# A change to a kernel

A Trainium2 kernel in raw Bass. Each change is traced through the code before it is run; then its result is given, and at the end why.

## The inputs

From the reference program:

~~~python
kernel_name = 'mk_sandwich_d2_jaxref_r8_255d4e'
~~~

The reference program's inputs, by name, type and shape:

~~~text
L0_attn_hidden_states: float32 [2, 1024, 256]
L0_attn_slope_rate: float32 [16, 1, 1]
L0_attn_w_qkv: float32 [6144, 256]
L0_attn_w_gate: float32 [2048, 256]
L0_attn_w_out: float32 [256, 2048]
L0_attn_norm_w: float32 [2048]
L0_ffn_gate_w: float32 [16, 256]
L0_ffn_w_gate_up: float32 [16, 256, 352]
L0_ffn_w_down: float32 [16, 176, 256]
L0_ffn_shared_gate_up: float32 [256, 704]
L0_ffn_shared_down: float32 [352, 256]
L1_attn_Wq: float32 [256, 256]
L1_attn_bq: float32 [256]
L1_attn_Wk: float32 [256, 32]
L1_attn_bk: float32 [32]
L1_attn_Wv: float32 [256, 32]
L1_attn_bv: float32 [32]
L1_attn_Wo: float32 [256, 256]
L1_attn_bo: float32 [256]
L1_ffn_w_gate_up: float32 [2048, 256]
L1_ffn_w_down: float32 [256, 1024]
~~~

## The kernel

This version passes the check below. Parts that the changes do not touch are left out, as marked.

~~~python
import math
import numpy as np
import concourse.bass as bass
from concourse import mybir
from concourse.alu_op_type import AluOpType as ALU
from contextlib import ExitStack
F32 = mybir.dt.float32
F32R = mybir.dt.float32r
BF16 = mybir.dt.bfloat16
I32 = mybir.dt.int32
ACT = mybir.ActivationFunctionType
AX = mybir.AxisListType
P = 128
BATCH, SEQ, HID = 2, 1024, 256
TOK = BATCH * SEQ
TT = TOK // P
KT = HID // P
SEG = 512
SEGS = TOK // SEG
TPS = SEG // P
# ... lines 21 to 25 left out
def three_passes(nc, out, lhs, rhs, first=True, last=True, skip=False):
    (lh, ll), (rh, rl) = lhs, rhs
    nc.tensor.matmul(out, lh, rh, start=first, stop=False, skip_group_check=skip)
    nc.tensor.matmul(out, lh, rl, start=False, stop=False, skip_group_check=skip)
    return nc.tensor.matmul(out, ll, rh, start=False, stop=last, skip_group_check=skip)
# ... lines 31 to 60 left out
    def banks(self, n, first=0):
        return [self.stack.enter_context(self.nc.psum_tensor(f"{self.name}_bank{i}", [P, SEG], F32)) for i in range(n)]
    def sem(self, name):
        self.sems.append(self.stack.enter_context(self.nc.semaphore(f"{self.name}_{name}")))
        return self.sems[-1]
class Chain:
    def __init__(self, eng, sem, base=0):
        self.eng, self.sem, self.base, self.n = eng, sem, base, 0
# ... lines 69 to 71 left out
    def link(self, ins):
        self.step(ins)
        self.wait()
# ... lines 75 to 78 left out
        self.keep = keep
        self.slopes, self.neg, self.cols = c.sb("slopes", [P, NH]), c.sb("neg", [P, NH]), c.sb("cols", [P, 1])
# ... lines 81 to 116 left out
class Norms:
    ROUNDS = SEGS + 2
    def __init__(self, c, keep, tag, y, banks, z_all=None, pool_from=SEGS + 1):
        self.pool_from, self.added, self.z_y_ready = pool_from, c.sem(f"{tag}_added"), c.sem(f"{tag}_z_y")
        self.keep, self.y, self.banks, self.z_all = keep, y, banks, z_all
# ... lines 122 to 126 left out
        self.spread_ready, self.root_ready, self.affine_ready, self.z_x_ready, self.turned, self.high, self.low = (
            c.sem(f"{tag}_{n}") for n in ("spread", "root", "affine", "z_x", "turned", "high", "low"))
        self.first = 0 if y is not None else 1
# ... lines 130 to 135 left out
    def dve_round(self, dve, chain, r, y_wait=None, split=True):
        n = r - self.first
        if r <= SEGS:
# ... lines 139 to 141 left out
            columns = []
# ... lines 143 to 210 left out
class AttentionOutput:
    def __init__(self, c, keep, y):
        self.keep, self.y = keep, y
        keep.more = c.sb("more", [P, 2048])
        keep.expert_down = c.row[0:IH, :].rearrange("p (e n f) -> p e n f", e=NE, n=2)
# ... lines 216 to 219 left out
    def columns(self, g):
        return slice(g * TPS, (g + 1) * TPS)
    def pe_sums(self, pe, g, banks):
        pe.wait_ge(self.ones_ready, 1)
        for j in range(TPS):
            toks = slice((g * TPS + j) * P, (g * TPS + j + 1) * P)
# ... lines 226 to 254 left out
def linear_attention(nc, keep, x, slope, w_pairs, wout_pairs, norm_w, output, after):
    with Scope(nc, "lin") as c:
        raw = c.sb("raw", [P, KT, 1024])
        w_hi, w_lo = c.sb("w_hi", [P, KT, 1024], F32R), c.sb("w_lo", [P, KT, 1024], F32R)
# ... lines 259 to 263 left out
        g_hi, g_lo = two("g_hi", F32R), two("g_lo", F32R)
# ... lines 265 to 268 left out
        bank = c.banks(8)
        sem = c.sem
        raw_in, raw_out_in, norm_sem = sem("raw_in"), sem("raw_out_in"), sem("norm_in")
        w_hi_done, w_lo_done, wo_done, wo_hi_done = sem("w_hi"), sem("w_lo"), sem("wo"), sem("wo_hi")
        q_mm, k_mm, v_mm, g_mm, t_mm, s_mm, d_mm, o_mm, w_mm = (sem(n + "_mm") for n in "qkvgtsdow")
        q_sb, k_sb, v_sb, th_sb, kd_sb, o_sb, sq_sb = (sem(n + "_sb") for n in ("q", "k", "v", "th", "kd", "o", "sq"))
        qd_sb, st_sb, state_sb, g_sb, acc_sb, squares_sb = (sem(n + "_sb") for n in ("qd", "st", "state", "g", "acc", "squares"))
        heads_sb, own, norms_own, zeroed = sem("heads"), sem("own"), sem("norms_own"), sem("zeroed")
        decays = Decays(c, keep)
        norms = Norms(c, keep, "norms", None, bank[2:4])
# ... lines 279 to 286 left out
        COL = {("q", 0): 0, ("k", 0): 1, ("q", 1): 2, ("k", 1): 3, ("g", 0): 4, ("g", 1): 5}
        def pe_pass(pe, hp, first, last_pass=False):
            def project(job, a, to, seg):
                cols = slice(COL[job, a] * P, (COL[job, a] + 1) * P)
                toks = slice(seg * SEG, (seg + 1) * SEG)
                for f in range(KT):
                    last = three_passes(nc, to[:], (w_hi[:, f, cols], w_lo[:, f, cols]),
                                        (keep.xT_hi[:, f, toks], keep.xT_lo[:, f, toks]), f == 0, f == KT - 1)
                return last
            pe.wait_ge(w_hi_done, 2 * hp + 2)
            pe.wait_ge(w_lo_done, 2 * hp + 2)
            for seg in range(SEGS):
# ... lines 299 to 316 left out
                for b in range(2):
                    if not (first and seg <= 1):
                        pe.wait_ge(acc_sb, 2 * t - 3 + b)
                    for j in range(2):
                        toks = slice(seg * SEG + (2 * b + j) * P, seg * SEG + (2 * b + j + 1) * P)
# ... lines 322 to 337 left out
                for a in range(2):
                    pe.wait_ge(q_sb, 2 * t + 2)
                    pe.wait_ge(k_sb, 2 * t + 2)
                    for j in range(TPS):
                        cols = slice(j * P, (j + 1) * P)
# ... lines 343 to 362 left out
                for a in range(2):
# ... lines 364 to 366 left out
                    for j in range(TPS):
                        cols = slice(j * P, (j + 1) * P)
# ... lines 369 to 453 left out
        def dve_pass(dve, hp, first, last, chain, norms_chain=None):
            for seg in range(SEGS):
# ... lines 456 to 468 left out
                for a in range(2):
                    dve.wait_ge(q_sb, 2 * t + 1 + a)
                    dve.tensor_tensor(C4(qd[:, a, :]), C4(q[:, a, :]), q_dec[:, a:a + 1, :].broadcast_to([P, TPS, P]),
                                      ALU.mult).then_inc(qd_sb, 1)
                for a in range(2):
                    dve.wait_ge(s_mm, 2 * t + 1 + a)
                    dve.tensor_tensor(C4(st[:, a, :]), C4(bank[2 + a][:]), mask[:, a:a + 1, :].broadcast_to([P, TPS, P]),
                                      ALU.mult).then_inc(st_sb, 1)
# ... lines 477 to 485 left out
                for a in range(2):
                    dve.wait_ge(d_mm, 2 * t + 1 + a)
                    for j in range(n_states(seg)):
# ... lines 489 to 492 left out
                        else:
                            dve.wait_ge(state_sb, states(t, seg, a, j) if j else states(t - 1, seg - 1, a, n_states(seg - 1)))
                            dve.scalar_tensor_tensor(new, state[:, a, j, :], c_dec[:, a:a + 1], grown, ALU.mult, ALU.add).then_inc(state_sb, 1)
# ... lines 496 to 589 left out
    keep.x = c.sb("x", [P, TT, HID])
    keep.xT_hi = c.sb("xT_hi", [P, KT, TOK], F32R)
    keep.xT_lo = c.sb("xT_lo", [P, KT, TOK], F32R)
    keep.ident = c.sb("ident", [P, P])
# ... lines 594 to 601 left out
class Affine:
    def __init__(self, c, tag, used):
# ... lines 604 to 607 left out
        self.used, self.power, self.powered = used, sb("power", [P, TPS]), c.sem(f"{tag}_powered")
# ... lines 609 to 617 left out
    def dve_quick_scale(self, dve, chain, g):
# ... lines 619 to 622 left out
        dve.scalar_tensor_tensor(self.shift[:], self.mean_var[:, :, 0], -1.0, self.scale[:], ALU.mult, ALU.mult).then_inc(self.ready, 1)
# ... lines 624 to 626 left out
    def scale_and_shift(self, eng, chain, g):
# ... lines 628 to 630 left out
        if g:
            eng.wait_ge(self.used, g)
        eng.wait_ge(self.powered, 1)
        chain.link(eng.tensor_tensor(self.scale[:], self.var[:], self.power[:], ALU.pow))
        eng.tensor_tensor(self.shift[:], self.t[:], self.scale[:], ALU.mult).then_inc(self.ready, 1)
class AddNorm:
    def __init__(self, c, keep, tag, y, z=None, added=None):
# ... lines 638 to 685 left out
        last = act.activation(z[:, j, :], tiles[:, j, :], ACT.Identity, scale=affine.scale[:, j:j + 1], bias=affine.shift[:, j:j + 1])
    return last
class TurnNorm:
    def __init__(self, c, keep, tag, z):
        self.keep, self.banks, self.z = keep, None, z
        self.z_ready, self.turned, self.high, self.low = (c.sem(f"{tag}_{n}") for n in ("z", "turned", "high", "low"))
# ... lines 692 to 699 left out
    def pe_turn(self, pe, g):
        pe.wait_ge(self.z_ready, g + 1)
        for k in range(KT):
            if g:
                pe.wait_ge(self.low, KT * (g - 1) + k + 1)
# ... lines 705 to 707 left out
    def act_high(self, act, g):
        for k in range(KT):
            act.wait_ge(self.turned, KT * g + k + 1)
            act.activation(self.keep.xT_hi[:, k, g * SEG:(g + 1) * SEG], self.banks[k][:], ACT.Copy).then_inc(self.high, 1)
    def dve_low(self, dve, g):
        for k in range(KT):
            dve.wait_ge(self.high, KT * g + k + 1)
            at = slice(g * SEG, (g + 1) * SEG)
            dve.tensor_tensor(self.keep.xT_lo[:, k, at], self.banks[k][:], self.keep.xT_hi[:, k, at].bitcast(F32),
                              ALU.subtract).then_inc(self.low, 1)
class Fetched:
    def __init__(self, c, widths, up, down):
        self.widths = widths
        self.raw = up.rearrange("p (k n) -> p k n", k=KT)
        self.raw_d = down.rearrange("p (j f) -> p j f", f=HID)
        self.up_in, self.down_in = c.sem("up_in"), c.sem("down_in")
    def load(self, sp, w_up, w_down):
        for f in range(KT):
            sp.dma_start(self.raw[:, f, :], w_up[f * P:(f + 1) * P, :]).then_inc(self.up_in, DMA)
        for j, w in enumerate(self.widths):
# ... lines 728 to 730 left out
class SwigluWeights:
    def __init__(self, c, widths, fetched=None):
        J, W = len(widths), sum(widths)
        n_up = KT * 2 * W
        if fetched is None:
            self.loaded = c.sb("loaded", [P, n_up + J * HID + LOADED_PAD])
            fetched = Fetched(c, widths, self.loaded[:, 0:n_up], self.loaded[:, n_up:n_up + J * HID])
        self.raw, self.raw_d, self.up_in, self.down_in, self.load = fetched.raw, fetched.raw_d, fetched.up_in, fetched.down_in, fetched.load
        self.w_lo, self.w_hi = c.sb("w_lo", [P, KT, 2 * W], F32R), c.sb("w_hi", [P, KT, 2 * W], F32R)
        self.d_lo, self.d_hi = c.sb("d_lo", [P, J, HID], F32R), c.sb("d_hi", [P, J, HID], F32R)
        self.up_hi, self.down_hi, self.up_lo, self.down_lo = (c.sem(n) for n in ("up_hi", "down_hi", "up_lo", "down_lo"))
class Swiglu:
    def __init__(self, nc, c, keep, y, banks, widths, start=0, weights=None, place=None):
        self.start = start
        place = place or c
        self.nc, self.keep, self.y, self.bank, self.widths = nc, keep, y, banks, widths
        self.J, self.W = len(widths), sum(widths)
        self.starts = [sum(widths[:j]) for j in range(self.J)]
        J, W = self.J, self.W
        self.weights = w = weights or SwigluWeights(c, widths)
        self.split_before = False
        self.parts = {g: (g * TPS, TPS) for g in range(SEGS)}
        self.raw, self.raw_d, self.w_lo, self.w_hi, self.d_lo, self.d_hi = w.raw, w.raw_d, w.w_lo, w.w_hi, w.d_lo, w.d_hi
# ... lines 754 to 761 stand in the diff
        w = self.widths[j]
        act.wait_ge(self.up_in, KT * DMA)
        for cols in self.columns(j):
            act.activation(self.w_hi[:, :, cols], self.raw[:, :, cols], ACT.Copy).then_inc(self.up_hi, 1)
        act.wait_ge(self.down_in, self.J * DMA)
        act.activation(self.d_hi[0:w, j, :], self.raw_d[0:w, j, :], ACT.Copy).then_inc(self.down_hi, 1)
    def dve_low(self, dve, j):
        w = self.widths[j]
        for i, cols in enumerate(self.columns(j)):
            dve.wait_ge(self.up_hi, 2 * j + i + 1)
            dve.tensor_tensor(self.w_lo[:, :, cols], self.raw[:, :, cols], self.w_hi[:, :, cols].bitcast(F32), ALU.subtract).then_inc(self.up_lo, 1)
        dve.wait_ge(self.down_hi, j + 1)
        dve.tensor_tensor(self.d_lo[0:w, j, :], self.raw_d[0:w, j, :], self.d_hi[0:w, j, :].bitcast(F32), ALU.subtract).then_inc(self.down_lo, 1)
    def tokens(self, g):
        first, count = self.parts[g]
        return slice(first * P, (first + count) * P), slice(0, count * P)
    def act_step(self, act, g, j):
        n, w = (g - self.start) * self.J + j, self.widths[j]
        b = n % 2
# ... lines 781 to 787 stand in the diff
        first, count = self.parts[g]
        for t in range(first, first + count, 2):
            act.activation(self.y[:, t:t + 2, :].rearrange("p t f -> p (t f)"), self.bank[4 + t % TPS // 2][:], ACT.Copy).then_inc(self.y_sb, 1)
    def dve_step(self, dve, chain, g, j):
        n, w = (g - self.start) * self.J + j, self.widths[j]
        b = n % 2
        _, wide = self.tokens(g)
# ... lines 795 to 804 stand in the diff
        b = n % 2
        _, wide = self.tokens(g)
        dve.wait_ge(self.silu_sb, n + 1)
        dve.wait_ge(self.u_mm, n + 1)
        if n >= 2:
            dve.wait_ge(self.h_sb, n - 1)
        dve.tensor_tensor(self.h[0:w, b, wide], self.silu[0:w, b, wide], self.bank[2 + b][0:w, wide], ALU.mult).then_inc(self.product_sb, 1)
    def act_round(self, act, g, j):
        n, w = (g - self.start) * self.J + j, self.widths[j]
        b = n % 2
        _, wide = self.tokens(g)
        act.wait_ge(self.product_sb, n + 1)
        if n >= 2:
            act.wait_ge(self.down_mm, n - 1)
        act.activation(self.h_hi[0:w, b, wide], self.h[0:w, b, wide], ACT.Copy).then_inc(self.rounded, 1)
    def dve_rest(self, dve, g, j):
        n, w = (g - self.start) * self.J + j, self.widths[j]
        b = n % 2
        _, wide = self.tokens(g)
        h, h_hi, h_lo = (a[0:w, b, wide] for a in (self.h, self.h_hi, self.h_lo))
        dve.wait_ge(self.product_sb, n + 1)
        dve.wait_ge(self.rounded, n + 1)
        dve.tensor_tensor(h_lo, h, h_hi.bitcast(F32), ALU.subtract).then_inc(self.h_sb, 1)
    def pe_up(self, pe, g, j):
# ... lines 829 to 838 stand in the diff
                                    (self.keep.xT_hi[:, f, toks], self.keep.xT_lo[:, f, toks]), f == 0, f == KT - 1)
            last.then_inc(sem, 1)
# ... lines 841 to 857 stand in the diff
def feed_forward(nc, keep, y, before, turn, fetched, out):
    with Scope(nc, "ffn") as c:
        bank = c.banks(8)
        net = Swiglu(nc, c, keep, y, bank, FFN, weights=SwigluWeights(c, FFN, fetched))
        turn.banks = bank[6:8]
# ... lines 863 to 869 stand in the diff
            def _(sp):
                for g in range(SEGS + 1):
                    sp.wait_ge(after.added, g + 1)
                    first, count = net.parts[g]
                    at = slice(first, first + count)
                    sp.dma_start(out[:, at, :], keep.x[:, at, :]).then_inc(stored, DMA)
                sp.wait_ge(stored, (SEGS + 1) * DMA)
            @block.gpsimd
            def _(pool):
                chain = Chain(pool, pool_own)
# ... lines 880 to 893 left out
            def _(dve):
                chain = Chain(dve, own)
# ... lines 896 to 899 left out
                for g in range(SEGS):
                    late = LATE if g == 0 else 0
                    for j in range(J):
# ... lines 903 to 908 left out
                        if 2 <= j < 4 and g:
                            dve.wait_ge(net.y_sb, 2 * g)
# ... lines 911 to 915 left out
                for j in range(J):
                    net.dve_step(dve, chain, SEGS, j)
                    if j == 3:
                        dve.wait_ge(net.y_sb, 2 * LAST + 1)
# ... lines 920 to 923 left out
                dve.wait_ge(net.y_sb, 2 * LAST + 2)
# ... lines 925 to 957 left out
            def _(pe):
                for g in range(SEGS):
                    pe.wait_ge(turn.low, KT * (g + 1))
# ... lines 961 to 978 left out
class Router:
    def __init__(self, nc, c, keep, banks, place):
        self.nc, self.keep = nc, keep
        self.logits_bank, self.turned_bank, self.ranks_bank, self.tokens_bank = banks
# ... lines 983 to 985 left out
        self.g_hi, self.g_lo = c.sb("g_hi", [P, KT, P], F32R), c.sb("g_lo", [P, KT, P], F32R)
# ... lines 987 to 1002 left out
        self.before, self.every = c.sb("before", [P, P], BF16), c.sb("every", [P, P], BF16)
# ... lines 1004 to 1029 left out
        made, upto, before = self.made, self.upto, self.before
# ... lines 1031 to 1055 left out
    def dve_token_one_hot(self, dve, chain, b):
# ... lines 1057 to 1059 left out
        chain.step(dve.tensor_tensor(self.token_hot[b][:, 0], self.tile_hot, self.by_pairs(self.token_tile_no[:], SLOT_TILES), ALU.mult))
        chain.wait()
        dve.tensor_scalar(self.token_hot[b][:, 1], self.tile_hot, self.part_no[:, 0:1], None, ALU.mult).then_inc(self.token_hot_ready, 1)
    def pe_tokens(self, pe, b):
        pe.wait_ge(self.row_hot_ready, b + 1)
        pe.wait_ge(self.token_hot_ready, b + 1)
        for t in range(TT):
            last = pe.matmul(self.tokens_bank[:, 0:2 * SLOT_TILES].rearrange("p (a s) -> p a s", a=2), self.row_hot[b][:, t // 2, :, t % 2],
                             self.token_hot[b][:, :, t // 2, :, t % 2], start=b == 0 and t == 0, stop=b == 1 and t == TT - 1, skip_group_check=True)
        last.then_inc(self.tokens_mm, 1)
    def dve_tokens(self, dve, chain):
        dve.wait_ge(self.tokens_mm, 2)
        chain.link(dve.tensor_scalar(self.token_f[:], self.tokens_bank[:, 0:SLOT_TILES], float(P), None, ALU.mult))
        chain.link(dve.tensor_tensor(self.token_f[:], self.token_f[:], self.tokens_bank[:, SLOT_TILES:2 * SLOT_TILES], ALU.add))
        dve.tensor_copy(self.keep.slot_token[:], self.token_f[:]).then_inc(self.slot_token_ready, 1)
    def act_gate(self, act):
        act.wait_ge(self.gate_in, DMA)
        act.activation(self.g_hi[:], self.gate[:], ACT.Copy).then_inc(self.gate_hi, 1)
# ... lines 1078 to 1092 stand in the diff
        if g:
            act.wait_ge(self.logits_T_mm, g)
        act.activation(self.logits_T[:].rearrange("e t p -> e (t p)"), self.logits_bank[0:NE, :], ACT.Copy).then_inc(self.logits_sb, 1)
    def pe_turn(self, pe, g):
        pe.wait_ge(self.logits_sb, g + 1)
        if g:
            pe.wait_ge(self.score_in, g)
        for t in range(TPS):
# ... lines 1101 to 1114 left out
    def dve_scores(self, dve, chain):
# ... lines 1116 to 1119 left out
        chain.link(dve.tensor_tensor(score[:], score[:], self.over_e(top[:]), ALU.mult))
# ... lines 1121 to 1134 left out
        chosen, every, bank = self.chosen, self.every, self.ranks_bank
# ... lines 1136 to 1159 left out
        both = rest.rearrange("p (b t) e -> p b t e", b=1).broadcast_to([P, 2, TT, NE])
# ... lines 1161 to 1179 left out
class Experts:
# ... lines 1181 to 1183 left out
    def __init__(self, c, keep, net, banks, tokens_x, sorted_y):
        self.keep, self.bank, self.tokens_x, self.sorted_y = keep, banks, tokens_x, sorted_y
# ... lines 1186 to 1191 left out
        self.silu = tiles(flat(net.silu), 2 * KT * P, 2, INNER)
# ... lines 1193 to 1195 left out
        self.xs_in, self.stored = keep.xs_in, [c.sem(f"stored{b}") for b in range(self.X)]
        self.down_in, self.x_turned, self.xT_sb, self.gu_mm, self.silu_sb, self.h_sb, self.h_turned, self.hT_sb, self.y_mm, self.ys_sb = (
            c.sem(n) for n in ("experts_down_in", "x_turned", "xT", "gu_mm", "silu_sb", "h_sb", "h_turned", "hT", "y_mm", "ys"))
    def sp_load(self, sp, w_down, first, end):
        sp.dma_start(self.down_w[:, first:end], w_down[first:end].rearrange("e i n f -> i e n f")).then_inc(self.down_in, DMA)
    def sp_store(self, sp):
        N, X = self.N, self.X
        for i in range(N):
            sp.wait_ge(self.ys_sb, i + 1)
            sp.dma_start(self.sorted_y[i * P:(i + 1) * P, :], self.ys[i % X]).then_inc(self.stored[i % X], DMA)
        for b in range(X):
            sp.wait_ge(self.stored[b], len(range(b, N, X)) * DMA)
# ... lines 1208 to 1214 left out
    def pe(self, pe):
        N, X, keep, bank = self.N, self.X, self.keep, self.bank
# ... lines 1217 to 1226 left out
        def up_product(i, e):
            b = i % 2
            pe.wait_ge(self.xT_sb, i + 1)
            if i >= 2:
                pe.wait_ge(self.h_sb, i - 1)
# ... lines 1232 to 1235 left out
        def turn_h(i):
            b = i % 2
            pe.wait_ge(self.h_sb, i + 1)
# ... lines 1239 to 1269 left out
    def act(self, act):
        N, bank = self.N, self.bank
        def copy_x(i):
            act.wait_ge(self.x_turned, i + 1)
            act.activation(self.xT[i % 2].rearrange("p k t -> p (k t)"), bank[i % 2][:, 0:HID], ACT.Copy).then_inc(self.xT_sb, 1)
        copy_x(0)
        copy_x(1)
        for i in range(N):
            act.wait_ge(self.gu_mm, i + 1)
            if i >= 2:
                act.wait_ge(self.h_sb, i - 1)
            act.activation(self.silu[i % 2], bank[2 + i % 2][:, 0:INNER], ACT.Silu).then_inc(self.silu_sb, 1)
            if i + 2 < N:
                copy_x(i + 2)
    def dve(self, dve):
        N, X, bank = self.N, self.X, self.bank
        for i in range(N + 2):
            if 1 <= i <= N:
# ... lines 1288 to 1291 left out
                dve.tensor_copy(self.hT[n % 2].rearrange("p k t -> p (k t)"), bank[4 + n % 2][0:IH, 0:HID]).then_inc(self.hT_sb, 1)
            if i < N:
                dve.wait_ge(self.silu_sb, i + 1)
                if i >= 2:
                    dve.wait_ge(self.h_turned, i - 1)
                dve.tensor_tensor(self.h[i % 2], self.silu[i % 2], bank[2 + i % 2][:, INNER:2 * INNER], ALU.mult).then_inc(self.h_sb, 1)
            if i >= 2:
                n = i - 2
                dve.wait_ge(self.y_mm, n + 1)
                if n >= X:
                    dve.wait_ge(self.stored[n % X], n // X * DMA)
                dve.tensor_copy(self.ys[n % X], bank[6 + n % 2][:, 0:HID]).then_inc(self.ys_sb, 1)
def close_attention_and_route(nc, keep, y, output, norms, w_up, w_down, gate_w, tokens_x, expert_up):
    keep.route = y, output, norms, w_up, w_down, gate_w, expert_up
def experts(nc, keep, expert_down, tokens_x, sorted_y):
    y, output, norms, w_up, w_down, gate_w, expert_up = keep.route
    with Scope(nc, "route") as c:
        bank = c.banks(8)
        normed = norms.z_all
# ... lines 1311 to 1317 stand in the diff
        L = SEGS - 1
        J = net.J
        STEPS = [(g, j) for g in range(SHARED_EARLY) for j in range(J)]
        with nc.Block() as block:
            @block.sync
            def _(sp):
                router.load(sp, gate_w)
                net.weights.load(sp, w_up, w_down)
                for e in range(NE):
                    sp.dma_start(keep.expert_up[:, e], expert_up[e]).then_inc(keep.expert_up_in, DMA)
                tiles = tokens_x.rearrange("(t p) f -> p t f", p=P)
                for g in range(SEGS):
                    sp.wait_ge(norms.z_x_ready, g + 1)
                    at = slice(g * TPS, (g + 1) * TPS)
                    sp.dma_start(tiles[:, at, :], normed[:, at, :]).then_inc(stored, DMA)
                sp.wait_ge(stored, SEGS * DMA)
                sp.wait_ge(norms.turned, KT * SEGS)
                work.sp_load(sp, expert_down, 0, 4)
                work.sp_load(sp, expert_down, 4, 8)
                sp.wait_ge(router.tokens_mm, 1)
                work.sp_load(sp, expert_down, 8, 10)
                work.sp_load(sp, expert_down, 12, 14)
                sp.wait_ge(router.tokens_mm, 2)
# ... lines 1341 to 1344 left out
            def _(pool):
                router.pool_constants(pool)
                pool.wait_ge(stored, SEGS * DMA)
                pool.wait_ge(router.slot_token_ready, 1)
                work.pool_gather(pool)
            @block.vector
            def _(dve):
                chain = Chain(dve, own)
                dve.memset(router.gate[:], 0.0).then_inc(router.zeroed, 1)
# ... lines 1354 to 1356 left out
                norms.dve_round(dve, chain, L, lambda half: dve.wait_ge(output.y_ready, 2 * L + half + 1), split=False)
# ... lines 1358 to 1390 left out
            def _(act):
# ... lines 1392 to 1404 left out
                norms.act_high(act, 2)
                router.act_score(act, 1)
                norms.act_apply(act, L + 1)
                router.act_logits(act, 2)
                norms.act_high(act, 3)
                router.act_score(act, 2)
                router.act_logits(act, 3)
                router.act_score(act, 3)
                router.act_exp(act)
# ... lines 1414 to 1428 left out
            @block.tensor
            def _(pe):
                output.pe_sums(pe, L, bank[0:2])
                norms.pe_turn(pe, 0)
                output.pe_turn(pe, L, bank[0:2])
                for g in range(SEGS):
                    if g:
                        norms.pe_turn(pe, g)
# ... lines 1437 to 1444 stand in the diff
                net.pe_down(pe, *STEPS[0])
                router.pe_ranks(pe)
                net.pe_up(pe, *STEPS[3])
                net.pe_down(pe, *STEPS[1])
                net.pe_up(pe, *STEPS[4])
                net.pe_down(pe, *STEPS[2])
                router.pe_tokens(pe, 0)
                net.pe_up(pe, *STEPS[5])
                router.pe_tokens(pe, 1)
                net.pe_down(pe, *STEPS[3])
                net.pe_down(pe, *STEPS[4])
                net.pe_down(pe, *STEPS[5])
# ... lines 1457 to 1462 stand in the diff
    keep.expert_of = c.sb("expert_of", [1, SLOT_TILES], I32)
    keep.slot_token = c.sb("slot_token", [P, SLOT_TILES], I32)
    keep.arrived = [c.sem(f"arrived{t}") for t in range(TT)]
    keep.xs_in = [c.sem(f"xs_in{b}") for b in range(4)]
    keep.k_moved = [c.sem(f"k_moved{b}") for b in range(BATCH)]
    keep.stored, keep.last_added = c.sem("stored"), c.sem("last_added")
    keep.k_zero, keep.v_zero, keep.v_one = c.sem("k_zero"), c.sem("v_zero"), c.sem("v_one")
def lay_out_moe(gate_w, w_gate_up, w_down):
    return {"gw": np.ascontiguousarray(gate_w.reshape(NE, KT, P).transpose(2, 1, 0)),
            "wgu": np.ascontiguousarray(w_gate_up.reshape(NE, KT, P, 2 * INNER).transpose(0, 2, 1, 3)),
            "wdn": np.ascontiguousarray(w_down.reshape(NE, 2, IH, HID).transpose(0, 2, 1, 3))}
# ... lines 1474 to 1476 left out
USED = SEQ // WIN * STEP + STEP
WPAIRS = SEQ // WIN // 2
GD = WG * WD
RR = REP // 4
class WindowWeights:
    def __init__(self, c):
        sb = c.sb
        self.wq, self.wq_hi, self.wq_lo = sb("wq", [P, KT, HID]), sb("wq_hi", [P, KT, HID], F32R), sb("wq_lo", [P, KT, HID], F32R)
        self.wkv, self.wkv_hi, self.wkv_lo = sb("wkv", [P, KT, P]), sb("wkv_hi", [P, KT, P], F32R), sb("wkv_lo", [P, KT, P], F32R)
        self.wo, self.bo = sb("wo", [P, RR, HID]), sb("bo", [P, HID])
        self.bq, self.bkv = sb("bq", [P, RR]), sb("bkv", [2 * GD, 1])
        self.zero, self.arrived, self.split_hi, self.split_lo = (c.sem(n) for n in ("wkv_zero", "win_arrived", "win_split_hi", "win_split_lo"))
    def sp_load(self, sp, w):
        loads = [(self.wq[:], w["Wq"].rearrange("(k p) n -> p k n", p=P))]
        loads += [(self.wkv[:, :, n * GD:(n + 1) * GD], w[name].rearrange("(k p) n -> p k n", p=P)) for n, name in enumerate(("Wk", "Wv"))]
        loads += [(self.bkv[n * GD:(n + 1) * GD, :], w[name]) for n, name in enumerate(("bk", "bv"))]
        loads += [(self.bq[:], w["bq"]), (self.wo[:], w["Wo"].rearrange("(r n) f -> n r f", n=P)),
                  (self.bo[:], w["bo"].rearrange("(o f) -> o f", o=1).broadcast_to([P, HID]))]
        self.loads = len(loads)
        sp.wait_ge(self.zero, 1)
        for to, source in loads:
            sp.dma_start(to, source).then_inc(self.arrived, DMA)
    def pool_zero(self, pool):
        pool.memset(self.wkv[:], 0.0).then_inc(self.zero, 1)
    def act_high(self, act):
        act.wait_ge(self.arrived, self.loads * DMA)
        act.activation(self.wkv_hi[:], self.wkv[:], ACT.Copy).then_inc(self.split_hi, 1)
# ... lines 1504 to 1508 left out
USED_TILES = (SEQ // 32 * 16 + 16 + P - 1) // P
TAIL_ROWS = (SEQ // 32 * 16 + 16) % P
PER_BATCH = TT // BATCH
class GroupNorm:
    def __init__(self, c, tag, keep, y, tiles, z, turned, power, by_tile=False, by_dve=()):
        self.keep, self.y, self.tiles, self.n, self.power = keep, y, tiles, len(tiles), power
# ... lines 1515 to 1520 left out
        self.added, self.turned, self.high, self.low = (c.sem(f"{tag}_{n}") for n in ("added", "turned", "high", "low"))
# ... lines 1522 to 1535 left out
    def pool_scale(self, pool, chain, k):
# ... lines 1537 to 1542 left out
        pool.tensor_tensor(self.shift[k][:], self.minus[k][:], self.scale[k][:], ALU.mult).then_inc(self.affine_ready[k], 1)
    def dve_apply(self, dve, k, tiles, done):
        dve.wait_ge(self.affine_ready[k], 1)
        for i in tiles:
            dve.tensor_scalar(self.part(k, i), self.source(k)[:, self.tiles[i], :], self.mean_var[k][:, i, 0:1], self.scale[k][:, i:i + 1],
                              ALU.subtract, ALU.mult).then_inc(done, 1)
# ... lines 1549 to 1553 left out
    def add(self, eng):
        eng.wait_ge(self.z_ready["y"], self.n)
        for first in range(0, self.n, TPS):
            count = min(TPS, self.n - first)
            xs = self.keep.x[:, self.tiles[first]:self.tiles[first] + count, :]
            eng.tensor_tensor(xs, xs, self.z["y"][first // TPS][:, 0:count, :], ALU.add).then_inc(self.added, 1)
# ... lines 1560 to 1582 left out
    def columns(self):
        first = self.tiles[0] * P
        return slice(first, first + SEG), slice(first + SEG, first + SEG + TAIL_ROWS)
# ... lines 1586 to 1598 left out
    def act_high(self, act, banks):
        at, _ = self.columns()
        for k in range(KT):
            act.wait_ge(self.turned, k + 1)
            act.activation(self.keep.xT_hi[:, k, at], banks[k][:], ACT.Copy).then_inc(self.high, 1)
    def tail(self, bank):
        return bank[:, 0:KT * TAIL_ROWS].rearrange("p (k i) -> p k i", k=KT)
    def act_high_tail(self, act, bank):
        act.wait_ge(self.turned, KT + 1)
        act.activation(self.keep.xT_hi[:, :, self.columns()[1]], self.tail(bank), ACT.Copy).then_inc(self.high, 1)
    def dve_low(self, dve, banks):
        at, _ = self.columns()
        for k in range(KT):
            dve.wait_ge(self.high, k + 1)
            dve.tensor_tensor(self.keep.xT_lo[:, k, at], banks[k][:], self.keep.xT_hi[:, k, at].bitcast(F32), ALU.subtract).then_inc(self.low, 1)
    def dve_low_tail(self, dve, bank):
        at = self.columns()[1]
        dve.wait_ge(self.high, KT + 1)
        dve.tensor_tensor(self.keep.xT_lo[:, :, at], self.tail(bank), self.keep.xT_hi[:, :, at].bitcast(F32), ALU.subtract).then_inc(self.low, 1)
def combine_and_norm(nc, keep, sorted_y, y, window, w):
    keep.sorted_y = sorted_y
def window_attention(nc, keep, y, weights, before, turn, fetched, w):
    with Scope(nc, "tail") as c:
# ... lines 1622 to 1625 left out
        bank = c.banks(8)
# ... lines 1627 to 1630 left out
        own, pool_own, taken = c.sem("own"), c.sem("pool_own"), c.sem("taken")
# ... lines 1632 to 1637 left out
        used = [GroupNorm(c, f"used{b}", keep, y, list(range(b * PER_BATCH, b * PER_BATCH + USED_TILES)), z, True, power, b == 0, (2, 3) if b == 0 else ()) for b in range(BATCH)]
# ... lines 1639 to 1642 left out
        wq_hi, wq_lo, wkv_hi, wkv_lo = weights.wq_hi, weights.wq_lo, weights.wkv_hi, weights.wkv_lo
# ... lines 1644 to 1658 left out
        q_mm, kv_mm, v_mm, q_sb, kv_sb, v_sb = (c.sem(n) for n in ("q_mm", "kv_mm", "v_mm", "q_sb", "kv_sb", "v_sb"))
        s_mm, most_sb, less_sb, prob_sb, t_mm, pT_sb, o_mm, raw_o_sb, inv_sb, o_sb, y_mm, y_sb = (
            c.sem(n) for n in ("s_mm", "most", "less", "prob", "t_mm", "pT", "o_mm", "raw_o", "inv", "o", "y_mm", "y_done"))
        k_moved, q_moved = keep.k_moved, [c.sem(f"q_moved{n}") for n in range(BATCH * RR)]
        HALF = USED // 2
        JOBS = [(b, rr, mq) for b in range(BATCH) for mq in range(4) for rr in range(RR)]
        NJ, NB = len(JOBS), len(JOBS) // BATCH
        kv_bank, q_bank, v_bank, tail_bank = (bank[0:2], turned), (bank[2:4], turned), (bank[5], bank[7]), (bank[2], bank[5])
# ... lines 1667 to 1688 left out
        with nc.Block() as block:
# ... lines 1690 to 1709 left out
            def _(pool):
# ... lines 1711 to 1734 left out
                for n in range(NJ):
# ... lines 1736 to 1739 left out
                    pool.tensor_tensor(o[n % 2].rearrange("p (j i d) -> p j i d", j=4, d=WD), raw_o[n % 2][:, :, 0:2 * GD].rearrange("p j (i d) -> p j i d", d=WD),
                                       inv[n % 2][:].rearrange("p (j i o) -> p j i o", j=4, o=1).broadcast_to([P, 4, 2 * WG, WD]), ALU.mult).then_inc(o_sb, 1)
# ... lines 1742 to 1752 left out
            def _(dve):
                chain = Chain(dve, own)
                (a, b), (c0, c1) = used, rest
                def weigh(group, *places):
                    for i in places:
                        t = group.tiles[i]
                        n = ORDER.index(t)
                        if t // TPS >= SHARED_EARLY:
                            dve.wait_ge(net.y_sb, 2 * (t // TPS - SHARED_EARLY + 1))
                        dve.wait_ge(arrived[t], 2 * DMA)
                        chain.link(dve.scalar_tensor_tensor(y[:, t, :], got[:, 0, n % RING, :], keep.weight1[:, t:t + 1], y[:, t, :], ALU.mult, ALU.add))
                        dve.scalar_tensor_tensor(y[:, t, :], got[:, 1, n % RING, :], keep.weight2[:, t:t + 1], y[:, t, :], ALU.mult, ALU.add).then_inc(taken, 1)
                        dve.wait_ge(taken, n + 1)
                        group.dve_stats(dve, chain, "y", i)
                def arrange(n, part):
                    dve.wait_ge(q_moved[n], 8 * DMA)
                    to, source = arranged(n, part)
                    dve.tensor_copy(to, source).then_inc(q3_sb[n], 1)
# ... lines 1771 to 1796 left out
                for i in range(NJ + 7):
# ... lines 1798 to 1839 left out
                    if 7 <= i and JOBS[i - 7][1] == RR - 1:
# ... lines 1841 to 1844 left out
                        dve.tensor_tensor(y[:, 2 * t:2 * t + 2, :], bank[5][:].rearrange("p (a f) -> p a f", a=2),
                                          bo[:].rearrange("p (o f) -> p o f", o=1).broadcast_to([P, 2, HID]), ALU.add).then_inc(y_sb, 1)
                        if t < 2:
                            dve.wait_ge(y_sb, t + 1)
# ... lines 1849 to 1852 left out
            def _(act):
                (a, b), (c0, c1) = used, rest
                def take_kv(b):
                    for n in range(2):
                        act.wait_ge(kv_mm, 2 * b + n + 1)
                        act.activation(kvT[:, b, n * HALF:(n + 1) * HALF], kv_bank[b][n][0:2 * GD, 0:HALF], ACT.Identity, bias=bkv[:, 0:1]).then_inc(kv_sb, 1)
                def take_q(b, rr):
                    for n in range(2):
                        i = (b * RR + rr) * 2 + n
                        act.wait_ge(q_mm, i + 1)
                        act.activation(qT[:, b, rr, n * HALF:(n + 1) * HALF], q_bank[b][n][:, 0:HALF], ACT.Identity, bias=bq[:, rr:rr + 1]).then_inc(q_sb, 1)
# ... lines 1864 to 1878 left out
                def arrange(n, part):
                    act.wait_ge(q_moved[n], 8 * DMA)
                    to, source = arranged(n, part)
                    act.activation(to, source, ACT.Copy).then_inc(q3_sb[n], 1)
# ... lines 1883 to 1952 left out
                        turn.act_apply(act, 0)
                turn.act_high(act, 0)
            @block.tensor
            def _(pe):
                def project(to, w_hi, w_lo, cols, b, n):
                    toks = slice(b * SEQ + n * HALF, b * SEQ + (n + 1) * HALF)
                    for f in range(KT):
                        last = three_passes(nc, to[:, 0:HALF], (w_hi[:, f, cols], w_lo[:, f, cols]),
# ... lines 1961 to 1970 stand in the diff
                        if rr:
                            pe.wait_ge(q_sb, i - 1)
                        elif b:
                            pe.wait_ge(kv_sb, 2 * b + n + 1)
                        project(q_bank[b][n], wq_hi, wq_lo, slice(rr * P, (rr + 1) * P), b, n).then_inc(q_mm, 1)
                def turn_v(b):
                    pe.wait_ge(vdup_sb, b + 1)
                    if b:
# ... lines 1979 to 1983 left out
                for n, step in enumerate(STEPS):
# ... lines 1985 to 1988 left out
                used[0].pe_turn(pe, turned)
                pe.wait_ge(net.h_sb, len(STEPS) - 1)
                used[0].pe_turn_tail(pe, tail_bank[0])
# ... lines 1992 to 1995 left out
                pe.wait_ge(net.y_sb, 2 * (SEGS - SHARED_EARLY))
                turn_v(0)
                for i in range(NJ + 7):
# ... lines 1999 to 2034 left out
                    if i == 1:
                        pe.wait_ge(used[0].low, KT + 1)
# ... lines 2037 to 2047 left out
                    if 6 <= i < NJ + 6 and JOBS[i - 6][1] == RR - 1:
# ... lines 2049 to 2051 left out
                        if t == 0:
                            pe.wait_ge(used[1].low, KT + 1)
                        else:
                            pe.wait_ge(y_sb, t)
# ... lines 2056 to 2065 left out
    keep = Keep()
# ... lines 2067 to 2085 left out
                before, turn = AddNorm(c_window, keep, "before", y), TurnNorm(c_window, keep, "turn", c_window.sb("turn_z", [P, TPS, HID])[:])
# ... lines 2087 to 2111 left out
~~~

## The check

Each version is built for the chip and then run in the instruction-level simulator with its race detector on. The run must end, and the outputs must be finite and agree with the reference within bounds. A version can fail by a data race, a semaphore race, a deadlock, NaN or inf, wrong values, a read of memory that it has not written, or a refusal by the build. The simulator fills memory that was never written with NaN and refuses most reads of bytes that still belong to an earlier tile. The race detector takes semaphore waits and drains, with what follows from them, as order. Queue order serves between TensorE's matmuls and transposes, except in the row-tile case below; on another engine it does not order a compute instruction's write after an earlier compute instruction's read, whatever the distance. It also counts as data races, when nothing orders them, two engines on one PSUM bank and 32-partition quadrant, reads included; two matmuls from different row tiles of one tiling mode into one bank and quadrant; and two Pool instructions in which different Q7 cores both read or both write the same 16 partitions, the cores being counted from each operand's start partition. A wait on an engine's compute instruction covers its earlier compute instructions. Most reads of SBUF or PSUM bytes last written under another tensor's name are refused, padding included.

## Change 1, to the kernel above

~~~diff
--- before.py
+++ after.py
@@ -754,8 +754,8 @@
         self.up_in, self.down_in, self.up_hi, self.down_hi, self.up_lo, self.down_lo = w.up_in, w.down_in, w.up_hi, w.down_hi, w.up_lo, w.down_lo
         self.silu, self.h = c.sb("silu", [P, 2, SEG]), c.sb("h", [P, 2, SEG])
         self.h_hi, self.h_lo = place.sb("h_hi", [P, 2, SEG], F32R), place.sb("h_lo", [P, 2, SEG], F32R)
-        self.g_mm, self.u_mm, self.down_mm, self.silu_sb, self.h_sb, self.y_sb = (
-            c.sem(n) for n in ("g_mm", "u_mm", "down_mm", "silu", "h", "y"))
+        self.g_mm, self.u_mm, self.down_mm, self.silu_sb, self.product_sb, self.rounded, self.h_sb, self.y_sb = (
+            c.sem(n) for n in ("g_mm", "u_mm", "down_mm", "silu", "product", "rounded", "h", "y"))
     def columns(self, j):
         return [slice(b + self.starts[j], b + self.starts[j] + self.widths[j]) for b in (0, self.W)]
     def act_high(self, act, j):
@@ -781,7 +781,7 @@
         _, wide = self.tokens(g)
         act.wait_ge(self.g_mm, n + 1)
         if n >= 2:
-            act.wait_ge(self.h_sb, n - 1)
+            act.wait_ge(self.product_sb, n - 1)
         act.activation(self.silu[0:w, b, wide], self.bank[b][0:w, wide], ACT.Silu).then_inc(self.silu_sb, 1)
     def act_output(self, act, g):
         act.wait_ge(self.down_mm, (g - self.start + 1) * self.J)
@@ -795,10 +795,12 @@
         h, h_hi, h_lo = (a[0:w, b, wide] for a in (self.h, self.h_hi, self.h_lo))
         dve.wait_ge(self.silu_sb, n + 1)
         dve.wait_ge(self.u_mm, n + 1)
-        chain.link(dve.tensor_tensor(h, self.silu[0:w, b, wide], self.bank[2 + b][0:w, wide], ALU.mult))
+        dve.tensor_tensor(h, self.silu[0:w, b, wide], self.bank[2 + b][0:w, wide], ALU.mult).then_inc(self.product_sb, 1)
         if n >= 2:
             dve.wait_ge(self.down_mm, n - 1)
-        chain.link(dve.tensor_copy(h_hi, h))
+        dve.wait_ge(self.product_sb, n + 1)
+        dve.tensor_copy(h_hi, h).then_inc(self.rounded, 1)
+        dve.wait_ge(self.rounded, n + 1)
         dve.tensor_tensor(h_lo, h, h_hi.bitcast(F32), ALU.subtract).then_inc(self.h_sb, 1)
     def dve_product(self, dve, g, j):
         n, w = (g - self.start) * self.J + j, self.widths[j]
@@ -829,10 +831,20 @@
         n, w = (g - self.start) * self.J + j, self.widths[j]
         b = n % 2
         toks, wide = self.tokens(g)
+        if n >= 2:
+            pe.wait_ge(self.product_sb, n - 1)
         if g == self.start and not self.split_before:
-            pe.wait_ge(self.up_lo, 2 * j + 2)
-        if n >= 2:
-            pe.wait_ge(self.h_sb, n - 1)
+            for i, (cols, to, sem) in enumerate(zip(self.columns(j), (self.bank[b], self.bank[2 + b]), (self.g_mm, self.u_mm))):
+                pe.wait_ge(self.up_hi, 2 * j + i + 1)
+                for f in range(KT):
+                    w_hi = self.w_hi[:, f, cols]
+                    self.nc.tensor.matmul(to[0:w, wide], w_hi, self.keep.xT_hi[:, f, toks], start=f == 0, stop=False)
+                    self.nc.tensor.matmul(to[0:w, wide], w_hi, self.keep.xT_lo[:, f, toks], start=False, stop=False)
+                pe.wait_ge(self.up_lo, 2 * j + i + 1)
+                for f in range(KT):
+                    last = self.nc.tensor.matmul(to[0:w, wide], self.w_lo[:, f, cols], self.keep.xT_hi[:, f, toks], start=False, stop=f == KT - 1)
+                last.then_inc(sem, 1)
+            return
         for cols, to, sem in zip(self.columns(j), (self.bank[b], self.bank[2 + b]), (self.g_mm, self.u_mm)):
             for f in range(KT):
                 last = three_passes(self.nc, to[0:w, wide], (self.w_hi[:, f, cols], self.w_lo[:, f, cols]),
@@ -841,17 +853,23 @@
     def pe_down(self, pe, g, j):
         n, w = (g - self.start) * self.J + j, self.widths[j]
         b = n % 2
-        pe.wait_ge(self.h_sb, n + 1)
+        pe.wait_ge(self.rounded, n + 1)
         if g == self.start and not self.split_before:
             pe.wait_ge(self.down_lo, j + 1)
         if g > self.start and j == 0:
             pe.wait_ge(self.y_sb, 2 * min(g - self.start, SEGS - 1 - self.start))
         first, count = self.parts[g]
+        h_hi, h_lo, d_hi, d_lo = self.h_hi[0:w, b], self.h_lo[0:w, b], self.d_hi[0:w, j, :], self.d_lo[0:w, j, :]
+        def place(t):
+            return self.bank[4 + (first + t) % TPS // 2][:, t % 2 * HID:(t % 2 + 1) * HID], slice(t * P, (t + 1) * P)
         for t in range(count):
-            to = self.bank[4 + (first + t) % TPS // 2][:, t % 2 * HID:(t % 2 + 1) * HID]
-            toks = slice(t * P, (t + 1) * P)
-            last = three_passes(self.nc, to, (self.h_hi[0:w, b, toks], self.h_lo[0:w, b, toks]), (self.d_hi[0:w, j, :], self.d_lo[0:w, j, :]),
-                                j == 0 and t % 2 == 0, j == self.J - 1, skip=True)
+            to, toks = place(t)
+            self.nc.tensor.matmul(to, h_hi[:, toks], d_hi, start=j == 0 and t % 2 == 0, stop=False, skip_group_check=True)
+            self.nc.tensor.matmul(to, h_hi[:, toks], d_lo, start=False, stop=False, skip_group_check=True)
+        pe.wait_ge(self.h_sb, n + 1)
+        for t in range(count):
+            to, toks = place(t)
+            last = self.nc.tensor.matmul(to, h_lo[:, toks], d_hi, start=False, stop=j == self.J - 1, skip_group_check=True)
         last.then_inc(self.down_mm, 1)
 FFN = [P] * 8
 LATE = 2
@@ -863,7 +881,7 @@
         LAST = SEGS - 1
         net.parts[LAST], net.parts[LAST + 1] = (LAST * TPS, 2), (LAST * TPS + 2, 2)
         after = AddNorm(c, keep, "after", y, keep.spare, keep.last_added)
-        own, pool_own, stored = c.sem("own"), c.sem("pool_own"), keep.stored
+        own, pool_own, stored = keep.ffn_own, c.sem("pool_own"), keep.stored
         J = net.J
         with nc.Block() as block:
             @block.sync
@@ -1078,15 +1096,20 @@
     def dve_gate(self, dve):
         dve.wait_ge(self.gate_hi, 1)
         dve.tensor_tensor(self.g_lo[:], self.gate[:], self.g_hi[:].bitcast(F32), ALU.subtract).then_inc(self.gate_lo, 1)
-    def pe_logits(self, pe, g):
+    def pe_logits(self, pe, norms, g):
         toks = slice(g * SEG, (g + 1) * SEG)
         if g == 0:
             pe.wait_ge(self.gate_lo, 1)
         else:
             pe.wait_ge(self.logits_sb, g)
+        pe.wait_ge(norms.high, KT * (g + 1))
         for f in range(KT):
-            last = three_passes(self.nc, self.logits_bank[:], (self.g_hi[:, f, :], self.g_lo[:, f, :]),
-                                (self.keep.xT_hi[:, f, toks], self.keep.xT_lo[:, f, toks]), f == 0, f == KT - 1)
+            x_hi = self.keep.xT_hi[:, f, toks]
+            self.nc.tensor.matmul(self.logits_bank[:], self.g_hi[:, f, :], x_hi, start=f == 0, stop=False)
+            self.nc.tensor.matmul(self.logits_bank[:], self.g_lo[:, f, :], x_hi, start=False, stop=False)
+        for f in range(KT):
+            pe.wait_ge(norms.low, KT * g + f + 1)
+            last = self.nc.tensor.matmul(self.logits_bank[:], self.g_hi[:, f, :], self.keep.xT_lo[:, f, toks], start=False, stop=f == KT - 1)
         last.then_inc(self.logits_mm, 1)
     def act_logits(self, act, g):
         act.wait_ge(self.logits_mm, g + 1)
@@ -1311,7 +1334,6 @@
         keep.spare = norms.z_y[:]
         norms.banks = bank[6:8]
         net = Swiglu(nc, c, keep, y, bank, SHARED, weights=keep.shared)
-        net.product_sb, net.rounded = c.sem("product"), c.sem("rounded")
         router = Router(nc, c, keep, (bank[4], bank[5], bank[6], bank[7]), net.weights.loaded)
         stored, own = c.sem("stored"), c.sem("own")
         work = Experts(c, keep, net, bank, tokens_x, sorted_y)
@@ -1437,8 +1459,7 @@
                         router.pe_turn(pe, g - 1)
                     if g == L:
                         net.pe_up(pe, *STEPS[0])
-                    pe.wait_ge(norms.low, KT * (g + 1))
-                    router.pe_logits(pe, g)
+                    router.pe_logits(pe, norms, g)
                 router.pe_turn(pe, L)
                 net.pe_up(pe, *STEPS[1])
                 net.pe_up(pe, *STEPS[2])
@@ -1457,6 +1478,7 @@
                 pe.wait_ge(router.tiles_ready, 1)
                 work.pe(pe)
 def moe_keep(keep, c):
+    keep.ffn_own = c.sem("ffn_own")
     keep.weight1, keep.weight2 = c.sb("weight1", [P, TT]), c.sb("weight2", [P, TT])
     keep.slots = c.sb("slots", [P, 2, TT], I32)
     keep.slot1, keep.slot2 = (keep.slots[:, b, :] for b in range(2))
@@ -1961,10 +1983,19 @@
                                             (keep.xT_hi[:, f, toks], keep.xT_lo[:, f, toks]), f == 0, f == KT - 1)
                     return last
                 def project_kv(b):
-                    pe.wait_ge(used[b].low, KT + 1)
+                    pe.wait_ge(used[b].high if b == 0 else used[b].low, KT + 1)
                     pe.wait_ge(weights.split_lo, 2)
                     for n in range(2):
-                        project(kv_bank[b][n], wkv_hi, wkv_lo, slice(0, P), b, n).then_inc(kv_mm, 1)
+                        toks = slice(b * SEQ + n * HALF, b * SEQ + (n + 1) * HALF)
+                        to = kv_bank[b][n][:, 0:HALF]
+                        for f in range(KT):
+                            nc.tensor.matmul(to, wkv_hi[:, f, 0:P], keep.xT_hi[:, f, toks], start=f == 0, stop=False)
+                            nc.tensor.matmul(to, wkv_lo[:, f, 0:P], keep.xT_hi[:, f, toks], start=False, stop=False)
+                        if b == n == 0:
+                            pe.wait_ge(used[b].low, KT + 1)
+                        for f in range(KT):
+                            last = nc.tensor.matmul(to, wkv_hi[:, f, 0:P], keep.xT_lo[:, f, toks], start=False, stop=f == KT - 1)
+                        last.then_inc(kv_mm, 1)
                 def project_q(b, rr):
                     for n in range(2):
                         i = (b * RR + rr) * 2 + n
~~~

### Trace

1. The hunks, in order.
- `Swiglu.__init__`: adds semaphores `product_sb` and `rounded` for every net.
- `act_step`: the wait before overwriting `silu[b]` becomes `product_sb >= n-1`.
- `dve_step`: two chain links become increments and waits on `product_sb` and `rounded`.
- `pe_up`: waits on `product_sb`; at the first group it splits into high and low matmuls, with `up_hi`/`up_lo` waits per column block (banks b and 2+b).
- `pe_down`: high passes after `rounded`, low passes after `h_sb` (banks 4 and 5).
- `feed_forward`: `own` becomes `keep.ffn_own`, created in `moe_keep`.
- `pe_logits`: takes `norms`; high passes after `norms.high`, low passes after `norms.low` (bank 4).
- `experts`: drops the two semaphores made by hand; the call site drops its wait.
- `project_kv`: for b=0 it waits on `used[0].high`, then on `low` inside n=0 (banks 0 and 1).

2. New names. `product_sb` and `rounded` exist before any method uses them, and the route net's duplicate is removed. `keep.ffn_own` comes from `moe_keep`, beside `keep.stored` and `keep.last_added`, which `feed_forward` already takes from there. The semaphore total cannot be formed from the printed lines. Growth is two for a net that had neither, while `own` moves and is now held from `moe_keep` on.

3. `dve_step`, written after read on one queue. Product n writes `h[b]`, which the subtract of n-2 read. Is that ordered?
- Step n-1 executes `dve.wait_ge(self.product_sb, n)`. That increment comes from product n-1, issued after subtract n-2, so the wait covers the subtract.
- For n=2: step 1 waits for `product_sb >= 2`, which covers subtract 0.
- Read after write: `product_sb >= n+1` precedes the copy, and `rounded >= n+1` precedes the subtract. The Trainium skill says that the Vector drain does not make such a read safe, so these semaphores are needed, and they are present.
- `h_hi` and `h_lo` are overwritten only after `down_mm >= n-1`, which follows the last matmul of down n-2.
- Any earlier chained DVE instruction that leaned on the removed links is still covered, because a wait on `product_sb` covers everything DVE issued earlier. Closed.

4. `act_step` and `pe_up` with `product_sb >= n-1`. For n=2 the value is 1, so product 0 is complete. Product 0 waited for `silu_sb >= 1`, so ACT's read of bank 0 is over, and the product itself read `silu[0]` and bank 2. Those are all the readers of what step 2 overwrites: `silu[0]`, bank 0 and bank 2. The first two steps need no wait. At n=7, `product_sb >= 6` means product 5 is done, which frees b=1.

5. Route's three-part form. `dve_product` keeps `if n >= 2: dve.wait_ge(self.h_sb, n - 1)`, so `h[b]` is not overwritten before `dve_rest` of n-2 has read it. `act_round` waits on `product_sb >= n+1`, so it comes after that too, and on `down_mm >= n-1` before it writes `h_hi`. `rounded` is incremented by ACT here and by DVE in `dve_step`. Could one net mix them? In the passing code `dve_step` did not increment `product_sb`, while `act_round` relied on `product_sb` reaching n+1 through `dve_product`, so the route net likely does not mix them.

6. `pe_up`, first group, j=0. `act_high` increments `up_hi` once per column block, giving 1 for gate and 2 for up. `dve_low` does the same on `up_lo`. The code waits on 2j+i+1, so gate needs 1 and up needs 2; with j=7 they are 15 and 16.
- The flags start only at f=0 of the high pass and stop at f=KT-1 of the low pass. Each bank holds one group, opened and closed before the next bank.
- Is `xT_lo` ready in the high loop? In `feed_forward`, `pe.wait_ge(turn.low, KT * (g + 1))` stands first. In route, `STEPS[0]` comes after `pe_logits` of g=0, which waits for `low` up to KT*1. `STEPS[1]` and `STEPS[2]` come after all logits.
- Later groups skip these waits, since group `start` has passed through every j.

7. `pe_down` arithmetic. For j=0, t=0 starts bank 4 and writes columns 0:256, then adds its `d_lo` pass. t=1 has no start; its columns 256:512 have clear bits after t=0's start, so the first pass overwrites and the second adds. The Trainium skill on PSUM states that start clears the bits of the whole bank over the written quadrants, not the data. t=2 and t=3 do the same in bank 5. The `h_lo` passes then add without a start. The last half group, with first%4 = 2, uses bank 5 only. Matmuls complete in program order, so `down_mm` covers all of them.

8. `pe_down` now writes banks 4 and 5 before `h_sb`. In route, bank 4 is the logits bank and bank 5 the turned bank. Can an earlier reader still be active?
- The printed ACT sequence from `act_high(act, 2)` to `act_exp` is contiguous and holds no net step. `pe_up(STEPS[0])` follows `norms.pe_turn` of g=3, queued behind logits of g=2, which needs `low` and so `high` of g=2. ACT's step 0 and round 0 therefore fall after `act_exp`.
- `rounded >= 1` thus covers `act_logits(3)` and `act_score(3)`. The body of `act_score` is left out; `score_in` is what PE's turn waits on before reusing bank 5. Ordered as far as printed.
- For later groups the `y_sb` wait still stands before the first matmul. Operands: `h_hi` is ready by `rounded`, `d_hi` and `d_lo` by `down_lo`, and `h_lo` by `h_sb`.

9. Does the weaker wait expose an overlaid buffer? Before `pe_tokens(pe, 1)`, PE formerly had `h_sb >= 4` through `pe_up(STEPS[5])`; now it has `product_sb >= 4` with `h_sb >= 3`. The instructions uncovered there are `act_round` and `dve_rest` of step 3, which use half b=1 of `h`, `h_hi` and `h_lo`. Step 5 uses the same half later still, so a load released by `tokens_mm` could not have owned it. PE's expert work begins after `pe_down(STEPS[5])`, which waits for `h_sb >= 6`.

10. `pe_logits`. For g=0: `gate_lo`, `high >= 2`, then `low >= 1` and `low >= 2`. For g=3: `logits_sb >= 3`, `high >= 8`, `low >= 7` and `low >= 8`. The bank's previous reader is covered by `logits_sb`. Norms' own `act_high` and low bodies are left out; the removed wait confirms that `low` totals KT per group. By g's end both low halves are waited for, so PE goes on with the same knowledge as before.

11. `project_kv(0)`. For n=0 the high matmuls write bank 0 before `used[0].low`. Was bank 0's last gate read finished?
- PE earlier executes `pe.wait_ge(net.h_sb, len(STEPS) - 1)`, printed before `pe_turn_tail` writes bank 2. That bank, like bank 0, belongs to even steps. Steps 0 to len-2 are therefore complete, and with an even count the last step uses banks 1 and 3.
- Lines 1992 to 1995, where the call probably sits, are left out.
- For n=1, bank 1 is written only after the `low >= KT+1` wait inside n=0, as before. For b=1 the first wait is still `low`.
- `high >= KT+1` covers the main and tail columns, so `xT_hi` is written. HALF is at most 512 columns, one bank. Start and stop form one group per bank.

12. No new wait depends on something issued after it. `up_hi` and `high` precede the lows, and `rounded` precedes `h_sb`. In `dve_step` the wait on `down_mm >= n-1` concerns step n-2, whose h was already produced. No cycle appears.

13. Weighing. No fault was found. The riskiest new access is `pe_down`'s early write of banks 4 and 5 in route, closed by `act.wait_ge(self.product_sb, n + 1)` and `rounded` behind ACT's final score copy. Next is bank 0 in `project_kv`, closed by the `h_sb >= len(STEPS) - 1` wait. What remains open is in left-out lines and in the semaphore count. The forecast is a pass.

Verdict before the run: it passes the check (chance of passing: 85 in 100).

### Result

The version passed the check. It also gave the right result on a Trainium2 chip.

## Why change 1 passed

A near version failed with a data race:

~~~text
PsumBankConflict: PSUM bank conflict (core 0): PE WRITE(tail_bank6) and the earlier DVE READ(tail_bank6) both use PSUM bank 6, partitions 0-31, and nothing orders them: the earlier instruction is DVE instruction #1258 and engine PE is only synchronized with DVE instructions through #1250.
Prior Instruction I-8410 : DVE TensorTensor wait:S[tail_used1_high]>=1 out=[dt.float32r@keep_xT_lo_set+1024:[[4096, 128], [1, 512]]] in=[dt.float32@tail_bank6_set:[[512, 128], [1, 512]], dt.float32@keep_xT_hi_set+1024:[[4096, 128], [1, 512]]] op=AluOpType.subtract  update:S[tail_used1_low]++1
[cut]
~~~

From that version to this one:

~~~diff
--- before.py
+++ after.py
@@ -882,5 +882,5 @@
         net.parts[LAST], net.parts[LAST + 1] = (LAST * TPS, 2), (LAST * TPS + 2, 2)
         after = AddNorm(c, keep, "after", y, keep.spare, keep.last_added)
-        own, pool_own, stored = c.sem("own"), c.sem("pool_own"), keep.stored
+        own, pool_own, stored = keep.ffn_own, c.sem("pool_own"), keep.stored
         J = net.J
         with nc.Block() as block:
@@ -1479,4 +1479,5 @@
                 work.pe(pe)
 def moe_keep(keep, c):
+    keep.ffn_own = c.sem("ffn_own")
     keep.weight1, keep.weight2 = c.sb("weight1", [P, TT]), c.sb("weight2", [P, TT])
     keep.slots = c.sb("slots", [P, 2, TT], I32)
@@ -1983,5 +1984,5 @@
                     return last
                 def project_kv(b):
-                    pe.wait_ge(used[b].high, KT + 1)
+                    pe.wait_ge(used[b].high if b == 0 else used[b].low, KT + 1)
                     pe.wait_ge(weights.split_lo, 2)
                     for n in range(2):
@@ -1991,5 +1992,5 @@
                             nc.tensor.matmul(to, wkv_hi[:, f, 0:P], keep.xT_hi[:, f, toks], start=f == 0, stop=False)
                             nc.tensor.matmul(to, wkv_lo[:, f, 0:P], keep.xT_hi[:, f, toks], start=False, stop=False)
-                        if n == 0:
+                        if b == n == 0:
                             pe.wait_ge(used[b].low, KT + 1)
                         for f in range(KT):
~~~

The delicate place is `project_kv`. With KT = 2, `used[b].high >= 3` shows that ACT has written all the new `xT_hi` columns. It says nothing about DVE, which still reads the turn's PSUM banks in `dve_low` to form `xT_lo`.

For b=0 that is enough. `kv_bank` is `(bank[0:2], turned)`, so the early matmuls, those of n=0, go to bank 0; the `xT_lo` passes and everything on bank 1 stand behind `used[0].low >= 3`. For b=1 the projection's output is `turned` itself, so PE must wait for the reader. `pe.wait_ge(used[b].high if b == 0 else used[b].low, KT + 1)` does this.

The near version waited on `used[b].high` for both batches. Its message shows the result: PE writes `tail_bank6` while the DVE subtract that reads `tail_bank6`, waits for `tail_used1_high >= 1` and increments `tail_used1_low` is unordered. PE knew DVE through #1250; the read is #1258. The PE instruction is not printed; likely it is the first high-part matmul of `project_kv(1)`.

The deciding rule comes from the check and the PSUM skill page: two engines on one bank and quadrant need an order. The `ffn_own` move does not bear on this message.

The trace in hindsight. The forecast was right. Step 11 decided it, with "For b=1 the first wait is still `low`", but did not say why that matters: `kv_bank[1]` is `turned`, which DVE's `dve_low` reads. Step 1's "(banks 0 and 1)" for `project_kv` is true for b=0, the only batch it speaks of; it leaves out that for b=1 the banks are `turned`, of which the near version's message names bank 6. Step 13's ranking passes over this place, putting the b=0 bank second.

The other counts hold on recount: `up_hi` 15 and 16 at j=7, `low` 7 and 8 at g=3, `h_sb` 4 against 3 in step 9.

Steps 5, 8 and 11 lean partly on left-out lines: route's choice of methods, the body of `act_score`, and the parity of `len(STEPS)`. The pass settles the doubts about those orders and the semaphore count for the checker; the chip run gave the right result.

To carry over. When a PE wait is weakened from the low half to the high half of a split, check for each batch whether the matmul's output bank is one that the low-half subtraction still reads. A semaphore for the written operand does not free a PSUM bank with a second reader, unless its increment is ordered after that reader's read.
